# A change to a kernel

A Trainium2 kernel in raw Bass for eight cores. Each change is traced through the code before it is run; then its result is given, and at the end why.

## The inputs

From the reference program:

~~~python
kernel_name = 'mk_sandwich_d1_jaxref_1024_826f98'
def setup_inputs(seed: int = 0):
    np.random.seed(seed)
    _w = jnp.asarray
    def _L0_attn_setup():
        import math
        import jax, jax.numpy as jnp
        import numpy as np
        N_HEAD = 16
        STEP_DIM = 4
        def _make_mask(T):
            m = jnp.tril(jnp.ones((T, T), dtype=jnp.float32))
            cols = jnp.arange(T)
            keep_col = cols % STEP_DIM != STEP_DIM - 1
            return m * keep_col[None, :].astype(jnp.float32)
        key = jax.random.key(seed)
        ks = jax.random.split(key, 9)
        B, T, C = (2, 2048, 1024)
        s = 1.0 / math.sqrt(C)
        return {'x': jax.random.normal(ks[0], (B, T, C), dtype=jnp.float32), 'Wq': jax.random.normal(ks[1], (C, C), dtype=jnp.float32) * s, 'bq': jnp.zeros((C,), dtype=jnp.float32), 'Wk': jax.random.normal(ks[2], (C, C), dtype=jnp.float32) * s, 'bk': jnp.zeros((C,), dtype=jnp.float32), 'Wv': jax.random.normal(ks[3], (C, C), dtype=jnp.float32) * s, 'bv': jnp.zeros((C,), dtype=jnp.float32), 'Wp': jax.random.normal(ks[4], (C, C), dtype=jnp.float32) * s, 'bp': jnp.zeros((C,), dtype=jnp.float32)}
    _L0_attn_in = _L0_attn_setup()
    def _L0_ffn_setup():
        import jax, jax.numpy as jnp
        import numpy as np
        NUM_OPS, B, T, D = (8, 8, 512, 1024)
        key = jax.random.key(seed)
        k1, k2, k3, k4 = jax.random.split(key, 4)
        x = jax.random.normal(k1, (B, T, D), dtype=jnp.float32)
        W = jax.random.normal(k2, (NUM_OPS, D, D), dtype=jnp.float32) * 0.02
        b = jnp.zeros((NUM_OPS, D), dtype=jnp.float32)
        logits = 0.001 * jax.random.normal(k3, (NUM_OPS,), dtype=jnp.float32)
        u = jax.random.uniform(k4, (NUM_OPS,), dtype=jnp.float32, minval=1e-06, maxval=1.0 - 1e-06)
        return {'x': x, 'W': W, 'b': b, 'logits': logits, 'u': u}
    _L0_ffn_in = _L0_ffn_setup()
    _d = {
        "L0_attn_x": _L0_attn_in["x"],
        "L0_attn_Wq": _L0_attn_in["Wq"],
        "L0_attn_bq": _L0_attn_in["bq"],
        "L0_attn_Wk": _L0_attn_in["Wk"],
        "L0_attn_bk": _L0_attn_in["bk"],
        "L0_attn_Wv": _L0_attn_in["Wv"],
        "L0_attn_bv": _L0_attn_in["bv"],
        "L0_attn_Wp": _L0_attn_in["Wp"],
        "L0_attn_bp": _L0_attn_in["bp"],
        "L0_ffn_W": _L0_ffn_in["W"],
        "L0_ffn_b": _L0_ffn_in["b"],
        "L0_ffn_logits": _L0_ffn_in["logits"],
        "L0_ffn_u": _L0_ffn_in["u"],
    }
    _x0 = _d["L0_attn_x"]
    _d["L0_attn_x"] = jax.random.normal(jax.random.fold_in(jax.random.key(seed), 1), (4, 4096, 1024), dtype=_x0.dtype)
    del _x0
    return _d
~~~

## The kernel

This version passes the check below. Parts that the changes do not touch are left out, as marked.

~~~python
import numpy as np
import ml_dtypes
import concourse.bass as bass
import concourse.mybir as mybir
from concourse.bass_utils import run_bass_kernel_spmd
from concourse.bass_core_rust import IndirectOffsetOnAxis
F32 = mybir.dt.float32
BF16 = mybir.dt.bfloat16
I32 = mybir.dt.int32
AF = mybir.ActivationFunctionType
ALU = mybir.AluOpType
AX = mybir.AxisListType
B, T, C, H, D = 4, 4096, 1024, 16, 64
# ... lines 14 to 20 left out
BAND = 86
# ... lines 22 to 26 left out
        key = 128 * j + np.arange(128)
# ... lines 28 to 31 left out
def steps_of(t):
    full = [[(c, 512, 0)] for c in range(6 * t)]
    diag = []
    for js in DIAG:
        off, parts = 0, []
# ... lines 37 to 41 left out
STEPS = []
# ... lines 43 to 48 left out
NP = len(STEPS) // 2
# ... lines 50 to 108 left out
def turned_units(u):
    return (*u, 0), (*u, 1)
# ... lines 111 to 113 left out
    return next((j for j in range(i - 1, -1, -1) if bank(j) == bank(i)), None)
# ... lines 115 to 125 left out
TILES = token_tiles()
# ... lines 127 to 132 left out
def token_order(text):
    out, i = [], 0
    text = "".join(text)
    while i < len(text):
        j = i + 1
        while j < len(text) and text[j].isdigit():
            j += 1
        out += [text[i]] * int(text[i + 1:j] or 1)
        i = j
    return out
def pe_queue():
    lead = [("turnin", u[1]) if u[0] == "T" else ("unit", (u, 0, slots(u))) for u in lead_units()]
    fills = pieces(singles(second_half())) + [x for n in range(1, 4) for x in pieces(proj_units(n))] + pieces(post_units())
    keys = {
        "fill": iter(lead + fills),
        "small": iter([("unit", (u, 0, 1)) for u in
                       [("N", "Q", 0, 1), ("C", 0, 1)] + [u for n in range(1, 4) for u in norm_units(n)]]),
        "token": iter([("turn", ("T", i)) for i in range(10, 40)]),
# ... lines 151 to 161 stand in the diff
        if kind == "unit" and part[1] == 0:
            out += part[0][1:] if part[0][0] == "P" else part[:1]
        if kind == "turn":
            halves = turned_units(part)
            out += halves if bank(len(out)) == 0 else halves[::-1]
    return out
def keys_in_turn():
    turn = {e: {} for e in ("dve", "act", "pool", "sp")}
    def job(engine, kind, *keys):
        turn[engine].setdefault(kind, []).extend(keys)
# ... lines 172 to 182 left out
        else:
            job("dve", "zadd" if u[0] == "O" else "fadd", u[1:])
    for _, kind, part in PE_Q:
# ... lines 186 to 192 stand in the diff
    job("dve", "ones", 0)
    for kind in ("stats", "apply"):
        job("dve", kind, *range(40))
    for kind in ("zstat", "x1", "xstat", "ln3"):
        job("dve", kind, *range(12))
    for kind in ("fstat", "final", "finish"):
        job("dve", kind, *range(10))
    for kind in ("zinv", "ynorm"):
        job("dve", kind, *range(32))
    for kind in ("tailz", "tailx"):
# ... lines 203 to 209 left out
    for kind in ("rstd", "feature"):
        turn["act"][kind] = list(range(10)) + turn["act"].get(kind, [])
    job("act", "exp", *range(2 * NP))
    for kind in ("tailzroot", "tailln", "tailcopy"):
        job("act", kind, *TAIL[2:])
    for kind in ("tailfroot", "tailout"):
# ... lines 216 to 220 left out
    for kind in ("wp", "wf"):
# ... lines 222 to 224 left out
    for kind in ("zroot", "x1root"):
# ... lines 226 to 228 left out
    job("sp", "consts", 0, 1, 2)
    job("sp", "token", *range(40))
    for kind in ("bcol", "brow", "biases"):
        job("sp", kind, 0)
    job("sp", "resid", *range(14))
    job("sp", "residx", 14, 15)
    job("sp", "store", *range(10))
    job("sp", "tailstore", *TAIL)
    return turn
NAMES = {
    "dve": {"f": "fixed", "s": "stats", "a": "apply", "q": "square", "n": "norm", "e": "evict", "l": "select",
            "b": "bound", "c": "cmax", "g": "negc", "z": "zinv", "o": "ynorm", "O": "ones",
            "d": "zadd", "t": "zstat", "x": "x1", "X": "xstat", "L": "ln3", "F": "fadd", "S": "fstat",
            "i": "final", "h": "finish", "T": "tailfs", "A": "tailz", "I": "tailx", "D": "tailadd",
            "r": "feature", "u": "turned", "y": "yturned", "C": "tailcopy", "Y": "ylast"},
    "act": {"w": "warm", "r": "rstd", "f": "feature", "e": "evict", "g": "gumbel", "c": "croot", "x": "exp",
            "t": "tailfroot", "a": "tailout", "i": "tailzroot", "l": "tailln",
            "u": "turned", "y": "yturned", "C": "tailcopy", "Y": "ylast"},
    "pool": {"l": "load", "r": "rstd", "m": "mask", "w": "wp", "f": "wf", "z": "zroot", "x": "x1root", "b": "bf",
             "o": "froot", "i": "biasrow", "t": "tailadd"},
    "sp": {"c": "consts", "t": "token", "i": "biases", "r": "resid", "s": "store", "l": "bcol", "w": "brow",
# ... lines 250 to 281 stand in the diff
TAKEN += [("U", s) for s in range(12)] + [("Y", k) for k in range(31)]
TAKERS = dict(zip(TAKEN, token_order(TAKEN_BY)))
def in_order(engine, turn):
    names, keys = NAMES[engine], {kind: iter(found) for kind, found in turn.items()}
    return [(i, names[c], next(keys[names[c]])) for i, c in enumerate(token_order(ORDER[engine]))]
TURN = keys_in_turn()
DVE_Q, ACT_Q, POOL_Q, SP_Q = [in_order(e, TURN[e]) for e in ("dve", "act", "pool", "sp")]
def numbers(queue, *kinds):
    out = {}
    for _, kind, key in queue:
        if kind in kinds:
# ... lines 293 to 298 stand in the diff
EVD_N = numbers(DVE_Q, "evict")
EVA_N = numbers(ACT_Q, "evict")
TURNED = {letter: (numbers(DVE_Q, kind), numbers(ACT_Q, kind))
          for letter, kind in (("T", "feature"), ("U", "turned"), ("Y", "yturned"))}
# ... lines 303 to 308 left out
BOUND_N = {}
for _, _kind, _key in DVE_Q:
# ... lines 311 to 315 left out
def build_nc():
# ... lines 317 to 355 left out
    Ksb = sb("Ksb", [128, 8, 8, 384], BF16)
# ... lines 357 to 361 left out
    Pr = sb("Pr", [128, 4, 2, 512], BF16)
# ... lines 363 to 374 left out
    half = sb("half", [128, 1], F32)
# ... lines 376 to 393 left out
    fmQ = over("fmQ", [128, 8, 512], BF16, "Ksb", 6 * 6144)
    xs_lead = xs_in + [over(f"xq{i}", [128, C], F32, "QY", 8192 + 4096 * i) for i in range(6)] + [over("xz", [128, C], F32, "Yp")]
    tok = [over(f"tok{i}", [128, C], BF16, "Ksb", 6 * 6144 + 8192 + 2048 * i) for i in range(2)]
# ... lines 397 to 412 left out
    ln3sT = [over(f"ln3sT{j}", [128, 8, 128], BF16, "QY", o) for j, o in enumerate((20480, 22528, 6144))] + [ln3T[0]]
# ... lines 414 to 416 left out
        return s % 4 if s < 14 else s - 10
    sps = [nc.alloc_psum_tensor(f"sps{i}", [128, 2, 512], F32) for i in range(2)]
# ... lines 419 to 425 stand in the diff
    s_tok = [sem(f"s_tok{i}") for i in range(3)]
    s_turnin = sem("s_turnin")
    s_turned = {letter: (sem(f"s_{name}d"), sem(f"s_{name}a"))
                for letter, name in (("T", "feat"), ("U", "rows"), ("Y", "yrow"))}
    s_cbf = sem("s_cbf")
    s_const = sem("s_const")
# ... lines 432 to 447 left out
    s_var = sem("s_var")
    s_rlead = sem("s_rlead")
# ... lines 450 to 455 stand in the diff
    s_norm = sem("s_norm")
    s_bnd = sem("s_bnd")
# ... lines 458 to 462 left out
    s_exp = sem("s_exp")
# ... lines 464 to 513 left out
    def evicted(u):
        if u[0] in "KQV":
            return (s_eva, EVA_N[u]) if u in EVA_N else (s_evd, EVD_N[u])
        if u[0] in "TUY":
            by = int(u[1] in TURNED[u[0]][1])
            return s_turned[u[0]][by], TURNED[u[0]][by][u[1]]
        if u[0] == "N":
            return s_norm, NORM_N[u]
# ... lines 522 to 527 stand in the diff
            engine.wait_ge(s_unit, max(UNIT_N["Q", row // 512 - 1, e] for e in range(8)))
        if what == "kv" and row >= 768:
            g = row // 384 - 2
            engine.wait_ge(s_unit, max(UNIT_N[u] for u in [("K", g, e) for e in range(8)] +
                                       [("V", g, sc, h) for sc in range(3) for h in range(2)]))
    def fm_view(i):
        _, _, slot, col = TILES[i]
# ... lines 535 to 542 stand in the diff
        return flat[:, :, 0:128 * blocks].rearrange("p a (c f) -> p a c f", f=128)
    def turned_place(u):
        if u[0] == "T":
            whole = fm_view(u[1])
        elif u[0] == "U":
            whole = ln3T[u[1] % 2][:]
        else:
            whole = QY[:, u[1] // 8, u[1] % 8, :].rearrange("p (b f) -> p b f", b=4)
        return whole.rearrange("p c (a f) -> p a c f", a=2)
    def turn_bank(i):
        return sps[i % 2][:, (i // 2) % 2, :].bitcast(BF16).rearrange("p (c f) -> p c f", c=8)
    def tensor_engine():
        PE = nc.tensor
        def wait_turned(letter, keys):
            for by in range(2):
                done = [TURNED[letter][by][i] for i in keys if i in TURNED[letter][by]]
                if done:
                    PE.wait_ge(s_turned[letter][by], max(done))
        def turnin(i):
            PE.wait_ge(s_apply, i + 1)
            if i >= 4:
                wait_turned("T", [i - 4])
            for c in range(8):
                mm = PE.transpose(turn_bank(i)[:, c, :], tok[i % 2][:, 128 * c:128 * c + 128], cbf[:, 160:288])
            mm.then_inc(s_turnin, 1)
        def bank_free(n):
            if bank_before(n - 1) is not None:
                free_sem, free_n = evicted(UNITS[bank_before(n - 1)])
                PE.wait_ge(free_sem, free_n)
        met = set()
        def inputs_ready(u):
            if u[0] in "KV" and ("KV", u[1]) not in met:
                met.add(("KV", u[1]))
                wait_turned("T", range(KV_TILE[u[1]], KV_TILE[u[1]] + 3))
            if u[0] == "Q" and ("Q", u[1]) not in met:
                met.add(("Q", u[1]))
                wait_turned("T", range(Q_TILE[u[1]], Q_TILE[u[1]] + 4))
            if u[0] == "O" and u[1] % 4 == 0 and u[2] == 0:
                wait_turned("Y", range(8 * (u[1] // 4), 8 * (u[1] // 4) + 8))
            if u[0] == "F" and u[2] == 0:
                wait_turned("U", [u[1]])
        def weights_ready(u):
            for r in range(2):
                if u[0] in "KQ" and u[1] == 0 and u[2] % 4 == 0:
                    PE.wait_ge(s_w["wk" if u[0] == "K" else "wq", u[2] // 4, r], 16)
                if u[0] == "V" and u[1:3] == (0, 0):
                    PE.wait_ge(s_w["wv", u[3], r], 16)
        def operands(u, c):
            if u[0] == "K":
                _, g, e = u
# ... lines 593 to 595 left out
            if u[0] == "V":
                _, g, sc, eh = u
                return fm[g % 2][:, c, 128 * sc:128 * sc + 128], wvb[:, c, 512 * eh:512 * eh + 512]
            _, s, eh = u
# ... lines 600 to 607 left out
        def pair(part):
# ... lines 609 to 615 left out
            for j in range(j0, j1):
# ... lines 617 to 623 left out
                if j < 8:
                    half_product(a, c, 0, True)
                    mm = half_product(b, c, 1, True)
                    if j == 7:
                        mm.then_inc(s_pairhalf, 1)
# ... lines 629 to 631 left out
            if j1 == 16:
                done_a.then_inc(s_unit, 1)
                done_b.then_inc(s_unit, 1)
        def unit(part):
# ... lines 636 to 639 left out
            ps = pj[bank(n - 1)]
            bank_free(n)
            if u[0] in "KQV":
                inputs_ready(u)
                weights_ready(u)
                for c in range(8):
                    lhs, rhs = operands(u, c)
                    w = 384 if u[0] == "K" else 512
                    mm = PE.matmul(ps[:, 0:w], lhs, rhs, start=(c == 0), stop=(c == 7))
            elif u[0] == "N":
                w = 384 if u[1] == "K" else 512
                PE.wait_ge(s_sq, SQ_N[u])
                for j in range(4):
                    mm = PE.matmul(ps[32 * j:32 * j + 32, 0:w], cbf[:, 0:32], ksq[:, w * j:w * j + w],
                                   start=True, stop=True, tile_position=(0, 32 * j))
            else:
                _, n0, h = u
                a, b = 4 * h, 4 * h + 4
                PE.wait_ge(s_bnd, BOUND_N[n0, h] + 3)
                mm = PE.matmul(ps[:, a:b], cbf[:, 32:160], prodm[:, a:b], start=True, stop=True)
            mm.then_inc(s_unit, 1)
        def turn(u):
            kind, i = u
            if kind == "T":
                rows, blocks = tok[i % 2], 8
                PE.wait_ge(s_apply, i + 1)
            elif kind == "U":
                rows, blocks = ln3, 8
                PE.wait_ge(s_ln3, i + 1)
# ... lines 669 to 697 stand in the diff
            needed = [(*u, x) for u in (("K", 2 * t), ("K", 2 * t + 1), ("Q", t)) for x in range(e, e + 4)]
            for numbers_of, ev_sem in ((EVA_N, s_eva), (EVD_N, s_evd)):
                done = [numbers_of[u] for u in needed if u in numbers_of]
                if done:
                    PE.wait_ge(ev_sem, max(done))
        def pv_ready(s):
            k, parts = STEPS[s]
            t, hp = k // 8, k % 8
            if k == 0:
                for c, _, _ in parts:
                    PE.wait_ge(s_evd, EVD_N["V", c // 3, c % 3, 0])
            if s == 0:
                for i in range(LEAD - 4, LEAD):
                    if bank(i) > 1:
                        ev_sem, ev_n = evicted(UNITS[i])
                        PE.wait_ge(ev_sem, ev_n)
            if s == 2 * FIRST[k]:
                if k and hp % 4 == 0:
                    PE.wait_ge(s_evd, max(EVD_N["V", g, sc, hp // 4] for g in (2 * t, 2 * t + 1) for sc in range(3)))
                if t == 3 and hp == 0:
# ... lines 718 to 722 left out
            else:
                PE.wait_ge(s_exp, s + 1)
        def pv(s, part):
            k, parts = STEPS[s]
            hp = k % 8
# ... lines 728 to 734 left out
            for i, (c, w, off) in enumerate(parts):
                for b in range(0, w, 128):
                    m = min(128, w - b)
                    first = begins and part != 1 and i == 0 and b == 0
                    for low, high, hd in rows:
                        h, at = 2 * hp + hd, 512 * hd + 65 * (b // 128)
                        mm = PE.matmul(yab[0:m, at:at + 65],
# ... lines 742 to 745 left out
            mm.then_inc(s_pv if part > 0 else s_pvhalf, 1)
        def tail_begin(s):
            if s == 12:
                PE.wait_ge(s_brow, 96)
                wait_turned("Y", range(24, 31))
            if s < 14:
                PE.wait_ge(s_exp, 2 * NP - 13 + s)
# ... lines 753 to 767 left out
        def y_last():
            PE.wait_ge(s_ynorm, 32)
            for b in range(4):
                mm = PE.transpose(flip_view(yab[:].rearrange("p (a f) -> p a f", a=2), 2)[:, b // 2, b % 2, :],
                                  Yp[:, 3, 128 * b:128 * b + 128], cbf[:, 160:288])
            mm.then_inc(s_yflip, 1)
        def tail_turn(s):
            PE.wait_ge(s_tln, s - 11)
            for c in range(8):
                mm = PE.transpose(flip_view(tail_ps[s - 10], 4)[:, c // 4, c % 4, :],
                                  ln3s[s % 2][:, 128 * c:128 * c + 128], cbf[:, 160:288])
            mm.then_inc(s_tflip, 1)
        def tail_f(s):
            if s == 10:
                PE.wait_ge(s_brow, 96)
                PE.wait_ge(s_fadd, FADD_N[9, 1])
                wait_turned("U", [11])
                wait_turned("Y", range(24, 31))
            if s == 11:
                PE.wait_ge(s_tdone, 2)
            if s < 12:
                wait_turned("U", [s])
# ... lines 790 to 793 left out
            for eh in range(2):
                bank = tail_ps[s - 10][:, eh, :]
                PE.matmul(bank, bsel[:], brow[:, 1, 512 * eh:512 * eh + 512], start=True, stop=False)
                for c in range(8):
                    mm = PE.matmul(bank, turned[:, c, :], wfb[:, c, 512 * eh:512 * eh + 512],
                                   start=False, stop=(c == 7))
                mm.then_inc(s_ft, 1)
        PE.wait_ge(s_cbf, 16)
        for _, kind, key in PE_Q:
# ... lines 803 to 805 left out
                turnin(key)
            elif kind == "qk":
# ... lines 808 to 814 stand in the diff
            elif kind == "tailt":
                tail_turn(key)
# ... lines 817 to 822 left out
    def vector_engine():
        V = nc.vector
# ... lines 825 to 834 left out
        def apply(i):
            st = lnst[:, i % 2, :]
            if i < 10:
                V.wait_ge(s_rlead, i + 1)
# ... lines 839 to 855 stand in the diff
                if u == ("V", 0, 0, 0):
                    V.wait_ge(s_bv, 16)
                dst = Vsb[:, 3 * g + sc, :].rearrange("p (h c) -> p h c", c=65)[:, 8 * eh:8 * eh + 8, 0:64]
                V.tensor_tensor(out=dst, in0=ps[:].rearrange("p (h c) -> p h c", c=64),
                                in1=bvb[:, 512 * eh:512 * eh + 512].rearrange("p (h c) -> p h c", c=64),
                                op=ALU.add).then_inc(s_evd, 1)
            elif u[0] == "K":
                _, g, e = u
                V.tensor_scalar(out=Ksb[:, g, e, :], in0=ps[:, 0:384], scalar1=bkc[:, e:e + 1], scalar2=None,
                                op0=ALU.add).then_inc(s_evd, 1)
            else:
                _, t, e = u
                V.tensor_scalar(out=QY[:, t, e, :], in0=ps[:], scalar1=bqc[:, e:e + 1], scalar2=None,
                                op0=ALU.add).then_inc(s_evd, 1)
        def square(u):
            _, what, n, half = u
            for numbers_of, ev_sem in ((EVA_N, s_eva), (EVD_N, s_evd)):
                done = [numbers_of[what, n, e] for e in range(4 * half, 4 * half + 4) if (what, n, e) in numbers_of]
                if done:
                    V.wait_ge(ev_sem, max(done))
            if SQ_N[u] > 1:
                V.wait_ge(s_unit, UNIT_N[SQUARES[SQ_N[u] - 2]])
            if what == "K":
                src = Ksb[:, n, 4 * half:4 * half + 4, :].rearrange("p e f -> p (e f)")
                V.tensor_tensor(out=ksq[:, 0:1536], in0=src, in1=src, op=ALU.mult).then_inc(s_sq, 1)
            else:
                src = QY[:, n, 4 * half:4 * half + 4, :].rearrange("p e f -> p (e f)")
                V.tensor_tensor(out=ksq[:], in0=src, in1=src, op=ALU.mult).then_inc(s_sq, 1)
        def norm(u):
            _, what, n, half = u
            ps = pj[bank(UNIT_N[u] - 1)]
            V.wait_ge(s_unit, UNIT_N[u])
            if what == "K":
                V.reduce_max(out=nkm[:, half, n:n + 1], in_=ps[:, 0:384], axis=AX.X).then_inc(s_norm, 1)
            else:
                V.reduce_max(out=nqm[:, half:half + 1], in_=ps[:], axis=AX.X).then_inc(s_norm, 1)
        def bound(key):
            n, h = key
            done = BOUND_N[key]
            V.wait_ge(s_norm, max(NORM_N["N", w, m, h] for w, m in (("K", 2 * n), ("K", 2 * n + 1), ("Q", n))))
            V.reduce_max(out=dgt[:, h:h + 1], in_=nkm[:, h, 0:2 * n + 2], axis=AX.X).then_inc(s_bnd, 1)
            V.wait_ge(s_bnd, done + 1)
            V.tensor_tensor(out=dgt[:, 2 + h:3 + h], in0=dgt[:, h:h + 1], in1=nqm[:, h:h + 1], op=ALU.mult).then_inc(s_bnd, 1)
            V.wait_ge(s_bnd, done + 2)
            V.tensor_scalar(out=prodm[:, 4 * h:4 * h + 4], in0=cfs[:, 16 + 4 * h:20 + 4 * h],
                            scalar1=dgt[:, 2 + h:3 + h], scalar2=None, op0=ALU.mult).then_inc(s_bnd, 1)
        def cmax(key):
            n, which = key
            a, b = 4 * which, 4 * which + 4
            V.wait_ge(s_unit, UNIT_N["C", n, which])
# ... lines 906 to 933 left out
        def sums(k):
            return yab[:].rearrange("p (h f) -> p h f", h=2)[:, :, 0:260].rearrange("p h (b c) -> p h b c", c=65)
        def zinv(k):
            V.wait_ge(s_pv, 2 * LAST[k] + 2)
            V.reciprocal(out=zi[:, k % 2, :].rearrange("p (h b) -> p h b", h=2),
                         in_=sums(k)[:, :, :, 64]).then_inc(s_zinv, 1)
# ... lines 940 to 946 stand in the diff
                                     in1=zi[:, k % 2, 4 * hd:4 * hd + 4].unsqueeze(2).broadcast_to([128, 4, 64]),
                                     op=ALU.mult)
            op.then_inc(s_ynorm, 1)
        def zadd(key):
# ... lines 951 to 954 left out
            V.wait_ge(s_unit, UNIT_N[u])
# ... lines 956 to 958 left out
            V.tensor_tensor(out=zf[:, 512 * eh:512 * eh + 512], in0=pj[bank(UNIT_N[u] - 1)][:],
# ... lines 960 to 980 left out
            V.bn_aggr(out=xt[:, 12:14], in_=xt[:, 0:12]).then_inc(s_xstat, 1)
        def layer3(s):
# ... lines 983 to 989 stand in the diff
            s, eh = key
            u = ("F", s, eh)
            if u == ("F", 0, 0):
                V.wait_ge(s_bf, 16)
            V.wait_ge(s_unit, UNIT_N[u])
            if s > 0:
                V.wait_ge(s_fin, 2 * s - 1)
            V.tensor_tensor(out=ff[:, 512 * eh:512 * eh + 512], in0=pj[bank(UNIT_N[u] - 1)][:],
# ... lines 998 to 1017 left out
        def tail_z(s):
            j = s - 10
            for eh in range(2):
                V.wait_ge(s_ot, 2 * (s - 12) + eh + 1)
                V.bn_stats(out=tst[:, j, 6 * eh:6 * eh + 6], in_=tail_ps[j][:, eh, :]).then_inc(s_tzbn, 1)
            V.wait_ge(s_tzbn, 2 * j - 2)
            V.bn_aggr(out=tst[:, j, 12:14], in_=tst[:, j, 0:12]).then_inc(s_tzst, 1)
        def tail_x(s):
# ... lines 1026 to 1029 left out
            V.scalar_tensor_tensor(out=x, in0=tail_ps[j], scalar=st[:, 15:16], in1=x,
# ... lines 1031 to 1040 left out
        def tail_fs(s):
            j = s - 10
            for eh in range(2):
                V.wait_ge(s_ft, 2 * j + eh + 1)
                V.bn_stats(out=tst[:, j, 32 + 6 * eh:38 + 6 * eh], in_=tail_ps[j][:, eh, :]).then_inc(s_tfbn, 1)
# ... lines 1046 to 1052 left out
                                in1=tmp[s - 10][:, 512 * eh:512 * eh + 512], op=ALU.add).then_inc(s_tadd15, 1)
        def turned(u):
            if u[0] == "U" and u[1] >= 2:
# ... lines 1056 to 1063 stand in the diff
        def y_last():
            V.wait_ge(s_yflip, 1)
            V.tensor_copy(out=QY[:, 3, 7, 0:256].rearrange("p (b f) -> p b f", b=2),
                          in_=flip_view(yab[:].rearrange("p (a f) -> p a f", a=2), 2)[:, 0]).then_inc(s_ylast, 1)
        for _, kind, key in DVE_Q:
# ... lines 1069 to 1077 left out
            elif kind == "select":
                V.wait_ge(s_const, 48)
# ... lines 1080 to 1126 left out
            elif kind == "turned":
                turned(("U", key))
            elif kind == "yturned":
                turned(("Y", key))
# ... lines 1131 to 1136 left out
    def scalar_engine():
        A = nc.scalar
        def rstd(i):
# ... lines 1140 to 1144 left out
            A.activation(out=st[:, 15:16], in_=st[:, 14:15], func=AF.Exp, scale=-0.5).then_inc(s_rlead, 1)
        def feature(i):
            if i >= 10:
                return turned(("T", i))
            A.wait_ge(s_turnin, i + 1)
            A.activation(out=fm_view(i), in_=turn_bank(i), func=AF.Copy).then_inc(s_turned["T"][1], 1)
        def turned(u):
            if u[0] == "U" and u[1] >= 2:
# ... lines 1153 to 1160 stand in the diff
            A.activation(out=ln3sT[s - 12][:, 4:8, :], in_=flip_view(tail_ps[s - 10], 4)[:, 1],
                         func=AF.Copy).then_inc(s_tcopy[1], 1)
        def y_last():
            A.wait_ge(s_yflip, 1)
            A.activation(out=QY[:, 3, 7, 256:512].rearrange("p (b f) -> p b f", b=2),
                         in_=flip_view(yab[:].rearrange("p (a f) -> p a f", a=2), 2)[:, 1],
# ... lines 1167 to 1176 stand in the diff
                A.activation(out=Ksb[:, g, e, :], in_=ps[:, 0:384], func=AF.Identity,
                             bias=bkc[:, e:e + 1], scale=1.0).then_inc(s_eva, 1)
            else:
                _, t, e = u
                A.activation(out=QY[:, t, e, :], in_=ps[:], func=AF.Identity,
                             bias=bqc[:, e:e + 1], scale=1.0).then_inc(s_eva, 1)
        def croot(key):
# ... lines 1184 to 1187 left out
            A.activation(out=cc[:, a:b], in_=cc[:, a:b], func=AF.Exp, scale=0.5, bias=cst[:, 1:2]).then_inc(s_croot, 1)
        def exp(s):
            k, parts = STEPS[s]
            wide = sum(w for _, w, _ in parts)
            if s == 2 * FIRST[k] and k % 4 == 0:
                A.wait_ge(s_negc, NEGC_N[k // 8, k % 8 // 4])
# ... lines 1194 to 1200 stand in the diff
            A.wait_ge(s_tzst, s - 11)
            A.activation(out=st[:, 14:15], in_=st[:, 13:14], func=AF.Ln, bias=cst[:, 0:1],
                         scale=1.0).then_inc(s_tzlog, 1)
            A.wait_ge(s_tzlog, s - 11)
            A.activation(out=st[:, 15:16], in_=st[:, 14:15], func=AF.Exp, scale=-0.5).then_inc(s_tzroot, 1)
        def tail_ln(s):
# ... lines 1207 to 1211 left out
            A.activation(out=st[:, 31:32], in_=st[:, 30:31], func=AF.Exp, scale=-0.5).then_inc(s_txroot, 1)
# ... lines 1213 to 1220 left out
        def tail_froot(s):
# ... lines 1222 to 1226 left out
            A.activation(out=st[:, 47:48], in_=st[:, 46:47], func=AF.Exp, scale=-0.5).then_inc(s_tfroot, 1)
# ... lines 1228 to 1245 left out
        for _, kind, key in ACT_Q:
# ... lines 1247 to 1281 left out
    def pool_engine():
# ... lines 1283 to 1292 left out
        def root(st, done):
# ... lines 1294 to 1297 left out
            G.tensor_tensor(out=st[:, 15:16], in0=st[:, 14:15], in1=half[:], op=ALU.pow).then_inc(done, 1)
# ... lines 1299 to 1310 left out
        def mask(s):
# ... lines 1312 to 1314 left out
            G.wait_ge(s_exp, s + 1)
            for c, w, off in parts:
                j = c - 6 * (k // 8)
                view = Pr[:, s % 4, :, off + w - BAND:off + w]
# ... lines 1319 to 1321 left out
        def bias_ground():
            G.wait_ge(s_unit, UNIT_N["O", 3, 1])
# ... lines 1324 to 1341 left out
        for _, kind, key in POOL_Q:
# ... lines 1343 to 1350 left out
            elif kind == "load":
                if key == 0:
                    G.memset(half[:], -0.5).then_inc(s_half, 1)
# ... lines 1354 to 1365 left out
            elif kind == "wp":
                G.wait_ge(s_unit, ALL_N["Q"])
                G.wait_ge(s_exp, 2 * BASE[2] + 25 + 9 * key)
                G.dma_start(out=wpb[:, key, :], in_=wp_d[128 * key:128 * key + 128, :]).then_inc(s_wp[key], 16)
            elif kind == "wf":
                G.wait_ge(s_sel, 8)
                G.wait_ge(s_unit, ALL_N["K"])
                G.wait_ge(s_exp, 2 * BASE[3] - 31 + 5 * key)
# ... lines 1374 to 1376 left out
            else:
                G.wait_ge(s_unit, ALL_N["V"])
                G.wait_ge(s_exp, 2 * BASE[3] + 31)
                G.indirect_dma_start(out=bfb[:], out_offset=None, in_=bf_d,
                                     in_offset=IndirectOffsetOnAxis(gidx[:, 0:1], 0)).then_inc(s_bf, 16)
    def sync_engine():
        S = nc.sync
        def token(i):
            what, row, _, _ = TILES[i]
# ... lines 1386 to 1397 left out
        for _, kind, key in SP_Q:
# ... lines 1399 to 1405 left out
            elif kind == "consts":
                S.dma_start(out=lub[:], in_=lu_d[0].partition_broadcast(128)).then_inc(s_lu, 16)
                S.dma_start(out=cfs[:], in_=cf_c).then_inc(s_const, 16)
                S.dma_start(out=bqc[:], in_=bq_d).then_inc(s_const, 16)
                S.dma_start(out=bkc[:], in_=bk_d).then_inc(s_const, 16)
            elif kind == "bcol":
                S.wait_ge(s_unit, UNIT_N["O", 3, 1])
# ... lines 1413 to 1420 left out
            elif kind == "biases":
                S.wait_ge(s_unit, ALL_N["V"])
                S.dma_start(out=bpb[:], in_=bp_d[0].partition_broadcast(128)).then_inc(s_bp, 16)
            elif kind == "resid":
                if key < 4:
                    S.wait_ge(s_unit, max(ALL_N.values()))
                    S.wait_ge(s_exp, 2 * BASE[3] + 5 + 6 * key)
# ... lines 1428 to 1430 left out
            elif kind == "residx":
                S.wait_ge(s_unit, UNIT_N["O", 7, 1])
                S.wait_ge(s_exp, 2 * BASE[3] + 61)
# ... lines 1434 to 1485 left out
    for core in range(8):
# ... lines 1487 to 1498 left out
    for core in range(8):
# ... lines 1500 to 1502 left out
~~~

## The check

Each version is built for the chip and then run in the instruction-level simulator with its race detector on. The run must end, and the outputs must be finite and agree with the reference within bounds. A version can fail by a data race, a semaphore race, a deadlock, NaN or inf, wrong values, a read of memory that it has not written, or a refusal by the build. The simulator fills memory that was never written with NaN and refuses most reads of bytes that still belong to an earlier tile.

## Change 1, to the kernel above

~~~diff
--- before.py
+++ after.py
@@ -151,11 +151,15 @@
         "row": iter([("turn", ("U", s)) for s in range(12)]),
         "y": iter([("turn", ("Y", k)) for k in range(31)]),
         "qk": iter([("qk", s) for s in range(2 * NP)]),
-        "pv": iter([("pv", (s, j)) for s in range(2 * NP) for j in (2,)]),
+        "pv": iter([("pv", (s, j)) for s in range(2 * NP) for j in ((0, 1) if s + 3 < 2 * NP else (2,))]),
         "end": iter(end_stream()),
     }
     names = {"f": "fill", "n": "small", "t": "token", "u": "row", "y": "y", "q": "qk", "p": "pv", "e": "end"}
-    return [(i, *next(keys[names[c]])) for i, c in enumerate(token_order(ORDER["pe"]))]
+    queue = []
+    for i, c in enumerate(token_order(ORDER["pe"])):
+        kind, key = next(keys[names[c.lower()]])
+        queue.append((i, "scoreturn" if c.isupper() else kind, key))
+    return queue
 def units_of(queue):
     out = []
     for _, kind, part in queue:
@@ -186,7 +190,7 @@
         if kind == "unit" and part[2] == slots(part[0]):
             for u in part_units(part[0]):
                 after_unit(u)
-        if kind == "turn":
+        if kind in ("turn", "scoreturn"):
             job(taker(part), {"T": "feature", "U": "turned", "Y": "yturned"}[part[0]], part[1])
     job("dve", "fixed", 0)
     job("dve", "select", 0)
@@ -250,32 +254,39 @@
            "a": "tailstore", "e": "residx"},
 }
 ORDER = {
-    "pe": ("f40qqf12nqqpptqqpnqptqqtpqpptpqqtqppypqyqptqqtqp4tqypqypqtqpf4qqf4qptqf4pf4qpppyqnqppyqppqf4qpf4pppy"
-           "yf8t4f24nf32tttf20qqf4nf8nnf4qf4qqnpqpf4qpf4qqpppf4qpf4qqpptpqqnqpqtpppqpntqpqypqf4qqf4qpppf4qqf4qp4"
-           "yqpnqpqf4qqf4qp4f4qqf4qppqptpqpqtpqpqtpqqptpqqyqppqyppqpf4qpf4qqppf4qf4qqppf4qf4qqppnppyqpqpf4qqf4qp"
-           "pqpf4qqf4qpf4qpf4qp4yqpf4qqf4qpqppptqqpptqpqptqpqpyqpqpf4pf4pf8yqqnf8nnf4qf4qqnqf8ppf4qpf4qqp4f4qpf4"
-           "qqpptqpqpnqpqtpqqpnqtpqf4qqf4p4yqpqf4qqf4qp4f4qqf4qppqpnpqpf4qqf4qppqf4qqf4p4yqpqf4qpfffqfqpppqffqfp"
-           "pqfpqfpqfpqffqpqnpqfffqfqpfpppfqpfqpfqpqpyqpqf4qqffppqfppqfqpqpfffqfqpfqffqp4fqpqpyqpfffqfqpfqfpqfpq"
-           "fpqppqffqffqpfqfppqffqpppqypqpffqfqfpfqfpqfpqfpqppqffqfpqfqpffqfqfpppnqffqppqfppqfpqfpqffqfqpppnqpnq"
-           "pyqpnqpqf4qqf4qpppffqfpqfpqfpqfpqfpqfpqppqypqpf4qqffppfqfpqpqfqfpqfpqfqfpqfpppqfpqfpqpnqpqpqpyqpqnp"
-           "f4qqf4qppqppqpqpqpqpqqpqf4qqf4pqppuppqpqypqpqpf4qqf4qppqppqpuqpqpqpf4qqf4qpqppuqqpqpf4qqf4pfqfp4ffqp"
-           "fqpfqpfqpfqpqpuqpqpqpyqpqpf4qqfffqfpqpppuqpqqpf4qqffpfqfqp4yqpqpffqfqfppqfpqfpqfqfppqpqupqpqpqf4qqff"
-           "fqfp4qffqpfqpfqfqffqfp4yqpqpqupqpqpqf4qqffppqfppqfpqpqpffqfqfppqfpqfqfpqfpqpqffqfqfp4ffqpfqpfqpqpuqp"
-           "qpqpyqpqpf4qqfffqfpqpppuqpqpqf4qqffppqfpfqqpppqypqpqpf4qqffppqfpqfpqpqpuqpqpqpf4qqfffqfpqpppfqfqfpqf"
-           "pqfpqffqfqp4yqpqpqupqpqpqf4qqf4qp4fqfpqfpqfqfpqfpqfpqfpppupe19"),
-    "dve": ("fssaasasassaleaeeqeeneeqeneeqsneasqeaenseseaaeeessqeanabescesge6qeenbracszaograszosasazroaszosasaase"
-            "zsoaseqzonyzoezoyerarasrasseaseqene7rarassaeseqeenqbeecngqeeneeqrzaonsbacsgaysezoeqynezoerarasrzaoys"
-            "saseeqzoenyeezeoeeyeezoasrarasezoeeqynqbeecngqeene6qranObrcrzgoeeyeeqeeneezoeeyeeqeenzoeeyeezoeeyeez"
-            "oeeyeeqeeznobqeecngqyneezoeeyeeqzoddtnbycgxddXtLxzdodXutyLxXFFSuLihddtuxXFzFoLSihddtuxyXLFFSuihzoddt"
-            "yxXLFFSuihddtxzXoFFLSyiuhddtxXFFzLoSihddtuxyXLFFSuihzoddtyxXLFFSuihddtxXzoFFLSyiuhddtxXLFFSzuoihTYTA"
-            "IAAIIACITCTCTCTD"),
-    "act": ("wrrffrfrrrgefffeeererfrfrffeecx7cfxxxfxfxyxyxxxfxfxyxyxfxxxexfxexyx6eyefe4feecx7exxxex5fxcxfx4exxxe"
-            "x6ex4ex6fx5yxxxexxxexxxex6ex12fx7yxecx18cx89cx35cx162YtatialiiCllilCtaCtaCtata"),
-    "pool": ("l12r4m7rmmmrmrmmrm4rmrmmrmmmrmrrm8r7m4rrm4rm8rrrmmrm10rmmmrm9wwwm4wmwmmmwmmmwmwm10fmmf7zm4xzxzbxomim"
-             "mmzixozxmmmomzxom4zxozm4xozxmommmzxommmzmxozmxmmmot5"),
-    "sp": ("t10ccct30ir4slrwsrsrsrsreesrsrsrsrsra6"),
+    "pe": ("f40qqf9pfffnqqpptpqqnpptqpqptqpptqp4qpptqqypppqtp4qpyqptqpppqtppqppqyqf4pf4pqp4tppqtqpppyppqpyqfqfff"
+           "qpf4qpf8pqp4npppqyqpypppfffpf4pfppttTTyf24nf32TTTf24qnf8nnqf4qf4qqnpqppfpfffqpf4ppqppfffpfpqf4pqptpp"
+           "pqnppqpqtpqpqppnpptppqppqypqfpfffqf4qpppqpf4qf4pppqpf8qqpnppqypppfffpfpqqfpfffpqppptpqtpqtpqppqppptq"
+           "pqyppqppf4qpfpfpfpfppqf4pqpffpffpqpfffpfqf4qpnqfpqfffqpf4pppqyppf4qfpfffqp6fpqffpfqpf4pppqpqf8pqqtpq"
+           "pptqpppqptqppffppqfpYpfppffqfqfpppqffpffpqf8pqf4ppqppnpqpqypppqnnpqppfqfffpqfpfffpppnpqpqf4qpf4pqppp"
+           "qyqpppf4qpfqfffqp4f4qpf4pqppqptpqpnqqptp5npqtppqppypqpffpffpqqfppfffpqppf4qpfpfffqpppqfffqfpfpqfppqp"
+           "ppfqfqpppqnpppqpyppqpffpqffqfqppfppqffppqpppqpfpqpffqpfqpfpfqfpfqp4qpfqfffqpfppfpfpqppqppfqppqppypqp"
+           "pnqpqfpfpqfppfqppfpqffqpfppqpqpfpqfpfqpfqfffpqppfp4qppypqpfpqpfpfqpfqppfpqfpfqpfpqpppqpfqpfqpfpqpfpq"
+           "pfpffqfpppqppqpypppqfqpffpfqfppqppfqppfqppfppqpqpfqffpqfpqpfpfqppfpfppqqfffqpfpqpfpfpfppqppfpqppqppp"
+           "qypqpnppqpfqfpfppqfpqpfqfqppffpppqpqpnnpqyqp4npqppfqpffpqfqpfppfqffp4qqffpqpffqpfpqppfpqffpqp4qppffq"
+           "pffqffpfppqppfpqqypppffppqfppfqfqppfpfpfqpfqfpqfppfqqpfpfpqpfpfqpppqqpnppqqpyqp4nppqp4fqfpqfpfppqfqp"
+           "pffpqpfqpppqpppqpfpqpfqpppqfpfqqpfffpqpqppfpqppqppqppqquppqpppypppfqpfqffppqpffpqqfp4qppqpqpfppqqp4q"
+           "ppqupppqpfqppfffqqpf4qppupppqqppf4qf4qpqfpfppfppfppqppffqppfqpppqpfqUppqppyqppfqffpqfpfppqfqfppfppqp"
+           "ppqppfqfUpfppqfqpfpfqpqffpqppqpfffqpfppfqp4fpqffqppqpppqpppqyqpppuqppqppfqpfqpfpqpfppqfpfpqfqfppqppq"
+           "pffpfqppfpqpfppqpqfqffqp5yppquppqpppqfpfqppfqppfpqpfpqpfpfqfqp5qfffqpfqfppqpfpqfpqpfpqpppqpppqfpqfpf"
+           "qpfffqqpfppfp4qpppuqpqppqppyqppfpfqpfqppfppqffqppfpqpfqp4qpuqppqpfpffqfqfpfqp5qpffpqqfqfpfppfppqfppq"
+           "fpqpfqppfqp4qpypqpqupppqppqppfpfqfpfqfqppffpqpfppqppqppfqppfffpqfppfqqfpfpqqpqp9yqupqqppfppqfffqpfff"
+           "pqpppqpfpqppqpfqfppqfpfqfpqppfpfpqfqppqppup4e19"),
+    "dve": ("fssaasasassalaeeeqneeqenqsnaseqansesaaeeeseeseqaneebecsasge5qeenrbacsazorgasrzsoasrazoarrszsoasearzo"
+            "syyaasezsqoenzoyezoraayeesqnrsaesae4seaearseeaqeenqbseecngqeeneseqranszboacraysseeqezonyeraraszgoray"
+            "seseqnazoeyeeseeezeorarresaezqoeenqbcnaqgseenzoeeyeeqarzonbrcryeeqzoeenye4zOoeeqygneezoeeyeezoeeye4z"
+            "oeeqynqbeezocnqyne4zogeeyeqddtnzobycxddXtLxddXzotyxXLFFuSLiddtxXFzFoLhSiddtyxXLFFhSguddzotixXFFLySuh"
+            "iddtxzXoFFLySuihddhtxXFFSLzoihddutyxXLFFuSddzotixXFFLhySuiddhtxFzoXFLSuihddtxXFFLuSzoiThYTAIAAICIACI"
+            "TCTCTTD"),
+    "act": ("wrrffrfrrrgffefe6reeerfrrfffecex6cfx5fyxxxyx5yxexxxfx4exexxyxxefe4fefefecx6exxex5fxxxcxxxexxexxxex4e"
+            "xxxfx6exxexxeexxxex15yxexxex4yx4cx8exxxex8cxexxxex101cx8ex32ux16cxxxux10ux105yx16YtaitailiCllCiCltaC"
+            "tatata"),
+    "pool": ("l12r4m6rmmmrmmrmmrm4rmmmrrmmmrmmmrmrm5r5mmrmmrrrmrm7rrmrm5rm6rm8rm16wm4wmmwmmw4mwmmmffmmmfmzfffxzff"
+             "m4xzxbom4zixozxim4ozxommmzmxozm4xozxom4zxom4zxozmxmmmot5"),
+    "sp": ("ct6cct34ir4slrsrsrsrseersrswrsrsrsara5"),
 }
-TAKEN_BY = ("ad7adddaadaddaad5adadadaaddadadaaddadadadadadadadadadadadad31adaada4ddadddadaaddadad17a5dad4addad16")
+TAKEN_BY = ("dddadadaada6ddadad4adaaddaaddaaadaadaddadadadadadaaddaaadadadadaaddadad19adaddad4adaadadadadddad7ada"
+            "ad8aaaddad6aad16a")
 PE_Q = pe_queue()
 UNITS = units_of(PE_Q)
 TAKEN = [u for u in UNITS if u[0] in "KQ"] + [("T", i) for i in range(10, 40)]
@@ -293,6 +304,11 @@
             out[key] = len(out) + 1
     return out
 UNIT_N = {u: i + 1 for i, u in enumerate(UNITS)}
+PLACES = [(kind, key) for _, kind, key in PE_Q if kind in ("qk", "scoreturn")]
+PLACE = {entry: i for i, entry in enumerate(PLACES)}
+SCORETURNS = [key for kind, key in PLACES if kind == "scoreturn"]
+SCORETURN_N = {u: i + 1 for i, u in enumerate(SCORETURNS)}
+assert PLACES[-2:] == [("qk", 2 * NP - 2), ("qk", 2 * NP - 1)]
 ALL_N = {letter: max(n for u, n in UNIT_N.items() if u[0] == letter) for letter in "KQVN"}
 PAIRS = [part[0] for _, kind, part in PE_Q if kind == "unit" and part[1] == 0 and part[0][0] == "P"]
 PAIR_N = {u: i + 1 for i, u in enumerate(PAIRS)}
@@ -419,7 +435,9 @@
     yab = nc.alloc_psum_tensor("yab", [128, 1024], F32)
     pjs = nc.alloc_psum_tensor("pj", [128, 2, 512], F32)
     pj = [pjs[:, i, :] for i in range(2)] + [yab[:, 512 * i:512 * i + 512] for i in range(2)]
-    tail_ps = [pjs[:], pjs[:], sps[0][:], sps[1][:], yab[:].rearrange("p (a f) -> p a f", a=2), pjs[:]]
+    def score_place(entry):
+        return sps[PLACE[entry] % 2]
+    tail_ps = [pjs[:], pjs[:], score_place(("qk", 2 * NP - 2))[:], score_place(("qk", 2 * NP - 1))[:], yab[:].rearrange("p (a f) -> p a f", a=2), pjs[:]]
     def sem(name):
         return nc.alloc_semaphore(name=name)
     s_lead = [sem(f"s_lead{i}") for i in range(10)]
@@ -450,6 +468,7 @@
     s_rstd = sem("s_rstd")
     s_apply = sem("s_apply")
     s_unit = sem("s_unit")
+    s_scoreturn = sem("s_scoreturn")
     s_evd = sem("s_evd")
     s_eva = sem("s_eva")
     s_sq = sem("s_sq")
@@ -522,6 +541,10 @@
         if u[0] == "C":
             return s_cmax, CMAX_N[u[1:]]
         return (s_zadd, ZADD_N[u[1:]]) if u[0] == "O" else (s_fadd, FADD_N[u[1:]])
+    def turn_done(u):
+        if u in SCORETURN_N:
+            return s_scoreturn, SCORETURN_N[u]
+        return s_unit, max(UNIT_N[half] for half in turned_units(u))
     def feature_free(engine, i):
         what, row, _, _ = TILES[i]
         if what == "q" and row >= 512:
@@ -535,8 +558,9 @@
         return fm[slot][:, :, col:col + 128]
     def x_of(i):
         return xs_lead[i] if i < 10 else xs_in[i % 3]
-    def turned_view(blocks):
-        flat = pjs[:].rearrange("p a f -> p (a f)").bitcast(BF16).rearrange("p (a f) -> p a f", a=2)
+    def turned_view(u, blocks):
+        banks = score_place(("scoreturn", u)) if u in SCORETURN_N else pjs
+        flat = banks[:].rearrange("p a f -> p (a f)").bitcast(BF16).rearrange("p (a f) -> p a f", a=2)
         return flat[:, :, 0:64 * blocks].rearrange("p a (c f) -> p a c f", f=64)
     def flip_view(banks, blocks):
         flat = banks.rearrange("p a f -> p (a f)").bitcast(BF16).rearrange("p (a f) -> p a f", a=2)
@@ -669,29 +693,46 @@
             else:
                 rows, blocks = Yp[:, i % 4, :], 4
                 PE.wait_ge(s_ynorm, i + 1)
-            for half in turned_units(u):
-                bank_free(UNIT_N[half])
-            view = turned_view(blocks)
+            if u in SCORETURN_N:
+                place_free(("scoreturn", u))
+            else:
+                for half in turned_units(u):
+                    bank_free(UNIT_N[half])
+            view = turned_view(u, blocks)
             done = [None, None]
             for c in range(blocks):
                 for h in range(2):
                     low = 64 * h
                     done[h] = PE.transpose(view[:, h, c, :], rows[low:low + 64, 128 * c:128 * c + 128],
                                            cbf[low:low + 64, 160 + low:224 + low], tile_position=(low, 0))
-            for half in done:
-                half.then_inc(s_unit, 1)
+            if u in SCORETURN_N:
+                done[1].then_inc(s_scoreturn, 1)
+            else:
+                for half in done:
+                    half.then_inc(s_unit, 1)
+        def place_free(entry):
+            if PLACE[entry] < 2:
+                if entry[0] == "scoreturn":
+                    wait_turned("T", range(10))
+                return
+            kind, key = PLACES[PLACE[entry] - 2]
+            if kind == "qk":
+                PE.wait_ge(s_exp, key + 1)
+            else:
+                free_sem, free_n = evicted((*key, 0))
+                PE.wait_ge(free_sem, free_n)
         def qk(s):
             k, parts = STEPS[s]
             t, hp = k // 8, k % 8
             if s == 2 * FIRST[k] and hp % 4 == 0:
                 qk_ready(t, hp)
-            if s >= 2:
-                PE.wait_ge(s_exp, s - 1)
+            place_free(("qk", s))
+            ps = score_place(("qk", s))
             for c, w, off in parts:
                 g, kc = c // 3, 128 * (c % 3)
-                PE.matmul(sps[s % 2][:, 0, off:off + w], Ksb[0:64, g, hp, kc:kc + 128],
+                PE.matmul(ps[:, 0, off:off + w], Ksb[0:64, g, hp, kc:kc + 128],
                           QY[0:64, t, hp, 0:w], start=True, stop=True, tile_position=(0, 0))
-                mm = PE.matmul(sps[s % 2][:, 1, off:off + w], Ksb[64:128, g, hp, kc:kc + 128],
+                mm = PE.matmul(ps[:, 1, off:off + w], Ksb[64:128, g, hp, kc:kc + 128],
                                QY[64:128, t, hp, 0:w], start=True, stop=True, tile_position=(64, 0))
             mm.then_inc(s_qk, 1)
         def qk_ready(t, e):
@@ -808,7 +849,7 @@
                 qk(key)
             elif kind == "pv":
                 pv(*key)
-            elif kind == "turn":
+            elif kind in ("turn", "scoreturn"):
                 turn(key)
             elif kind == "ylast":
                 y_last()
@@ -839,17 +880,21 @@
             else:
                 V.wait_ge(s_rstd, i - 9)
             if i >= 12:
-                V.wait_ge(s_unit, max(UNIT_N["T", i - 2, h] for h in range(2)))
+                V.wait_ge(*turn_done(("T", i - 2)))
             elif i >= 2:
                 V.wait_ge(s_turnin, i - 1)
             V.tensor_scalar(out=tok[i % 2][:], in0=x_of(i)[:], scalar1=st[:, 12:13], scalar2=st[:, 15:16],
                             op0=ALU.subtract, op1=ALU.mult).then_inc(s_apply, 1)
         def evict(u):
             ps = pj[bank(UNIT_N[u] - 1)]
+            if EVD_N[u] == 1:
+                V.wait_ge(s_const, 48)
             if u[0] == "V" and u[1] >= 6:
                 V.wait_ge(s_apply, 40)
             if u[0] == "K" and u[1] >= 6:
-                V.wait_ge(s_unit, max(UNIT_N["Q", 3, 6], UNIT_N["Q", 3, 7], *[UNIT_N["T", i, h] for i in (38, 39) for h in range(2)]))
+                V.wait_ge(s_unit, max(UNIT_N["Q", 3, 6], UNIT_N["Q", 3, 7]))
+                for i in (38, 39):
+                    V.wait_ge(*turn_done(("T", i)))
             V.wait_ge(s_unit, UNIT_N[u])
             if u[0] == "V":
                 _, g, sc, eh = u
@@ -940,7 +985,7 @@
         def ynorm(k):
             V.wait_ge(s_zinv, k + 1)
             if k >= 4:
-                V.wait_ge(s_unit, max(UNIT_N["Y", k - 4, h] for h in range(2)))
+                V.wait_ge(*turn_done(("Y", k - 4)))
             for hd in range(2):
                 op = V.tensor_tensor(out=Yp[:, k % 4, :].rearrange("p (b h d) -> p h b d", h=2, d=64)[:, hd],
                                      in0=sums(k)[:, hd, :, 0:64],
@@ -983,7 +1028,7 @@
             xt = xst[:, s % 2, :]
             V.wait_ge(s_xroot, s + 1)
             if s > 0:
-                V.wait_ge(s_unit, max(UNIT_N["U", s - 1, h] for h in range(2)))
+                V.wait_ge(*turn_done(("U", s - 1)))
             V.tensor_scalar(out=ln3[:], in0=xr[s % 4][:], scalar1=xt[:, 12:13], scalar2=xt[:, 15:16],
                             op0=ALU.subtract, op1=ALU.mult).then_inc(s_ln3, 1)
         def fadd(key):
@@ -1056,8 +1101,8 @@
                 V.wait_ge(s_unit, UNIT_N["F", u[1] - 2, 1])
             if u[0] == "T":
                 feature_free(V, u[1])
-            V.wait_ge(s_unit, max(UNIT_N[half] for half in turned_units(u)))
-            V.tensor_copy(out=turned_place(u), in_=turned_view(4 if u[0] == "Y" else 8)).then_inc(s_turned[u[0]][0], 1)
+            V.wait_ge(*turn_done(u))
+            V.tensor_copy(out=turned_place(u), in_=turned_view(u, 4 if u[0] == "Y" else 8)).then_inc(s_turned[u[0]][0], 1)
         def tail_copy(s):
             V.wait_ge(s_tflip, s - 11)
             V.tensor_copy(out=ln3sT[s - 12][:, 0:4, :], in_=flip_view(tail_ps[s - 10], 4)[:, 0]).then_inc(s_tcopy[0], 1)
@@ -1153,8 +1198,8 @@
                 A.wait_ge(s_unit, UNIT_N["F", u[1] - 2, 1])
             if u[0] == "T":
                 feature_free(A, u[1])
-            A.wait_ge(s_unit, max(UNIT_N[half] for half in turned_units(u)))
-            A.activation(out=turned_place(u), in_=turned_view(4 if u[0] == "Y" else 8),
+            A.wait_ge(*turn_done(u))
+            A.activation(out=turned_place(u), in_=turned_view(u, 4 if u[0] == "Y" else 8),
                          func=AF.Copy).then_inc(s_turned[u[0]][1], 1)
         def tail_copy(s):
             A.wait_ge(s_tflip, s - 11)
@@ -1167,10 +1212,12 @@
                          func=AF.Copy).then_inc(s_ylast, 1)
         def evict(u):
             ps = pj[bank(UNIT_N[u] - 1)]
-            if u == ("K", 0, 0):
+            if EVA_N[u] == 1:
                 A.wait_ge(s_const, 48)
             if u[0] == "K" and u[1] >= 6:
-                A.wait_ge(s_unit, max(UNIT_N["Q", 3, 6], UNIT_N["Q", 3, 7], *[UNIT_N["T", i, h] for i in (38, 39) for h in range(2)]))
+                A.wait_ge(s_unit, max(UNIT_N["Q", 3, 6], UNIT_N["Q", 3, 7]))
+                for i in (38, 39):
+                    A.wait_ge(*turn_done(("T", i)))
             A.wait_ge(s_unit, UNIT_N[u])
             if u[0] == "K":
                 _, g, e = u
@@ -1194,7 +1241,7 @@
             A.wait_ge(s_qk, s + 1)
             if s >= 4:
                 A.wait_ge(s_pv, s - 3)
-            A.activation(out=Pr[:, s % 4, :, 0:wide], in_=sps[s % 2][:, :, 0:wide], func=AF.Exp,
+            A.activation(out=Pr[:, s % 4, :, 0:wide], in_=score_place(("qk", s))[:, :, 0:wide], func=AF.Exp,
                          bias=negc[:, k:k + 1], scale=0.125).then_inc(s_exp, 1)
         def tail_zroot(s):
             st = tst[:, s - 10, :]
~~~

### Trace

1. Hunks in order.
 - `pe_queue`: `pv` keys become halves 0 and 1 for all steps but the last three; capital letters in `ORDER["pe"]` become `"scoreturn"`.
 - `keys_in_turn`: a scoreturn also gives its taker a job.
 - `ORDER`, `TAKEN_BY`: new strings for every queue.
 - `PLACES`, `PLACE`, `SCORETURN_N`: one numbering for the scores and scoreturns on `sps[0]` and `sps[1]`.
 - `tail_ps`: slots 2 and 3 come from `score_place`.
 - `s_scoreturn`: a new semaphore.
 - `turn_done`, `turned_view(u, blocks)`: choose semaphore and banks for a turned tile.
 - `turn`, `place_free`, `qk`: PE side on `sps`.
 - `apply`, `evict`, `ynorm`, `layer3`, `turned`, `exp`: waits and addresses follow.
 - `EVD_N[u] == 1` and `EVA_N[u] == 1`: first evictions wait for `s_const` 48.

2. Are the new strings consistent? `TAKEN` has 64 K, 32 Q, 30 T, 12 U and 31 Y, 169 in all. The first 96 letters of `TAKEN_BY` hold 41 `a`. The ACT string's `e` tokens add up to 41: 12 by `ecex6`, 25 by `x6exxex5`, 41 at `ex32`. Beyond the ten lead features, ACT has nine more `f`, and the next thirty letters of `TAKEN_BY` hold nine `a`. SP has one plus two `c`, 6 + 34 `t`, 4 + 4 + 2 + 3 + 1 = 14 `r`, ten `s` and 1 + 5 `a`. These match the jobs, so `next` does not run out there.

3. Do unit numbers survive? `units_of` reacts only to `"unit"` and `"turn"`, so a scoreturn adds nothing to `UNITS`, and `UNIT_N["T", i, 0]` does not exist for it. The printed readers were `apply`, both `evict`s, `ynorm`, `layer3` and both `turned`; each now calls `turn_done`. In `turn`, `bank_free(UNIT_N[half])` sits under the `else`. No printed lookup misses its key.

4. Who owns `sps` at each place? Entry p uses `sps[p % 2]`, and `place_free` looks at `PLACES[p - 2]`, the previous user of the same pair of banks. Without a scoreturn, `qk(s)` waits `s_exp >= s - 1`, the old value. For the run `TTT` at places p, p+1, p+2: the first two wait for whatever was two places back, exp by `s_exp >= key + 1`; the third waits for the copy out of the first through `evicted((*key, 0))`, which gives `s_turned["T"][by]` and its number. A score after a scoreturn waits the same way. Both kinds use both banks, so nothing is left uncovered.

5. The first two places: does anything still read `sps` from `turn_bank`? A first score needs K groups 0 and 1 and Q 0, whose `inputs_ready` waits on tiles 0 to 9. A scoreturn there would wait on `range(10)`. Closed.

6. Is one increment enough for two halves? `done[1].then_inc(s_scoreturn, 1)` covers `done[0]`, the preceding matmul in another row tile. The Trainium skill's TensorE page states that matmuls complete in program order even across tiles, and that a single increment on the last is sound. Half 0 writes bank 0 from row tile 0 and half 1 writes bank 1 from row tile 64, so no bank sees two row tiles from this turn.

7. Do readers use the same address and count? `turned` copies from `turned_view(u, ...)`, which selects `score_place(("scoreturn", u))` with the same test as PE. `SCORETURN_N` counts scoreturns in PE order and only they increment the semaphore, so the n-th increment belongs to the n-th key. The bf16 view has 2048 elements, two halves of 1024, and 8 blocks of 64 use 512 of each. DVE and ACT may read PSUM. An exp on one `sps` pair beside a DVE copy on the other is in different banks.

8. Overwrites of turned rows. `apply(i)` needs `tok[i % 2]` free and waits on tile i − 2; `ynorm(k)` waits on Y k − 4; `layer3(s)` on U s − 1. K groups 6 and 7 lie over `tok`, and now wait on 38 and 39 separately, which are the last users of the two buffers. `fmQ` is guarded by `UNIT_N["Q", 3, 6]` and `["Q", 3, 7]`.

9. Split PV. Half 0 increments `s_pvhalf` and half 1 increments `s_pv`, so `s_pv` still counts one per step: `zinv` waits `2 * LAST[k] + 2` and exp waits `s - 3` with the meaning unchanged. `first` excludes part 1, so the bank's bits are cleared once and part 1 adds. The danger is row tiles: halves with different `low` into the same `yab` bank must not overlap, which the Trainium skill's PSUM page lists as a collision. The `rows` table and any wait between halves are in lines left out (728 to 734), so this stays open. The existing `s_pvhalf` and `part != 1` show that the halves were provided for. Since every step below 2NP − 3 is split, a wait counted as s + 1 would fit from s = 0.

10. Deadlock. Exp of a score needs `s_pv` of four steps earlier, and the score two places later waits for it; PE must issue that PV first. In `f40qqf9pfffnqqpptp`, two scores go first, then one PV half, then two more scores that need only exp 0 and exp 1, which have no `s_pv` wait. A capital pair `TT` waits for exps whose `s_pv` waits are for PVs already issued unless the scores run more than four ahead of PV there; the printed beginning does not show that. On SP the first `a` precedes the last `r`; ACT has `Yta` before the first `i`, so tile 10 is finished without residual 13. The end stream's internals are left out.

11. Tail. The assertion fixes the last two places as scores 2NP − 2 and 2NP − 1. `tail_begin(12)` waits `s_exp >= 2NP - 1`, the exp of the former, and `tail_begin(13)` waits for 2NP. `tail_ps[2]` and `[3]` follow `score_place`, so parity changes do no harm.

12. Constants. SP now issues constants among the first tokens. `s_const` reaches 48 after three loads, and the first bias user on each engine waits for 48; later evictions follow on the same queue. The V bias keeps `s_bv`.

13. Weighing. No printed line gives a fault. The riskiest new access is the score-bank transpose over a score that exp may still read, closed by `PE.wait_ge(s_exp, key + 1)` in `place_free`. The remaining risks are the unprinted ordering of PV halves and a cycle in the long orders. The forecast is a pass.

Verdict before the run: it passes the check (chance of passing: 79 in 100).

### Result

The version passed the check.

## Why change 1 passed

A near version failed with a data race:

~~~text
RaceCondition: Single-core race (core 0)
READ(bkc_60) without proper synchronization with prior op WRITE(bkc_60) that updates s_const to 48, but this READ only waited on s_const >= 0. The prior op is SDMA packets on HWDGE queue of SP (qSPDynamicHW) engines 0,1,2,3,4,5,6,7,8,9,10,11,12,13,14,15 (#10 on engine 0).
Prior Instruction I-17774 :  SP DMACopy out=[dt.float32@bkc_60_set:[[8, 128], [1, 8]]] in=[dt.float32@bk_set:[[8, 128], [1, 8]]] queue=qSPDynamicHW mode=Copy oob_is_err=True cce_op=AluOpType.bypass single_packet=False ant_dge_precooked=True  update:S[s_const]+=16
[cut]
~~~

From that version to this one:

~~~diff
--- before.py
+++ after.py
@@ -888,4 +888,6 @@
         def evict(u):
             ps = pj[bank(UNIT_N[u] - 1)]
+            if EVD_N[u] == 1:
+                V.wait_ge(s_const, 48)
             if u[0] == "V" and u[1] >= 6:
                 V.wait_ge(s_apply, 40)
@@ -1211,5 +1213,5 @@
         def evict(u):
             ps = pj[bank(UNIT_N[u] - 1)]
-            if u == ("K", 0, 0):
+            if EVA_N[u] == 1:
                 A.wait_ge(s_const, 48)
             if u[0] == "K" and u[1] >= 6:
~~~

`ScalarE` evictions read `bkc` or `bqc`, which SP loads under `s_const`: three DMAs of 16 each, so only 48 says that all have landed.

In the kernel before the change `TAKEN_BY` begins with `a`, and the ACT wait was tied to one unit, `if u == ("K", 0, 0):`. The new `TAKEN_BY` begins `ddda`: ACT first evicts the fourth K or Q unit. If `("K", 0, 0)` leads the list (`lead_units` is left out), it now goes to DVE, ACT never meets the old condition, and its evictions have no wait on `s_const` of their own. `if EVA_N[u] == 1:` ties the wait to ACT's first eviction, whichever unit that is; later ones follow in the same in-order queue.

The near version still had the old condition. Its message reports a read of `bkc_60` that "only waited on s_const >= 0" against SP's DMA that brings the count to 48. The part printed here does not name the reader. The printed readers of `bkc` are the two `evict`s; on DVE `l` stands before the first `e`, and `select` begins with `V.wait_ge(s_const, 48)`, so every DVE eviction was already covered and the added DVE wait is a second guard. That leaves an ACT eviction.

The rule comes from the message and the skill's DMA page: data has landed only at the full increment, so a reader of an SP load must be ordered behind a wait that shows it. A stale bias on a chip was not run.

The trace in hindsight. The forecast was right. Step 12 decided it: "the first bias user on each engine waits for 48" names the guard whose ACT half the near version lacked. It did not notice that `ddda` moves the first unit off ACT, and step 13 ranked the score banks as riskiest instead.

One detail of step 8 is false: by the printed offsets `tok` begins at byte 6 * 6144 + 8192 = 45056 of `Ksb`, inside K group 7 (43008 to 49151), so group 6 does not lie over it but over `fmQ`; the waits cover both groups, so the step's conclusion stands. Recounted: 169 keys in `TAKEN`, 41 `a` in the first 96 letters, nine in the next thirty, 41 `e` and nineteen `f` on ACT, fourteen `r` on SP.

Step 9 left the PV halves' row tiles open, on lines left out; step 10 left a cycle in the orders open, and the end stream to lines left out. The pass settles these for the simulator only.

To carry over. When a change reassigns work between engines, check each one-time wait that is tied to a named work item: for every engine that reads the guarded buffer, it or another wait that covers the load must still come before that engine's first read, on that engine or on one whose later signal it waits for.
